# A change to a kernel

A Trainium2 kernel in raw Bass. Each change is traced through the code before it is run; then its result is given, and at the end why.

## The inputs

From the reference program:

~~~python
kernel_name = 'mk_adaln_ffn_d2_seqx_r8_380e8b'
~~~

The reference program's inputs, by name, type and shape:

~~~text
x: float32 [128, 32, 512]
cond_128: float32 [128, 128]
fside_S_0: float32 [32]
L0_cond_W0: float32 [128, 128]
L0_cond_b0: float32 [128]
L0_cond_W1: float32 [128, 128]
L0_cond_b1: float32 [128]
L0_cond_W2: float32 [128, 8]
L0_cond_b2: float32 [8]
L0_cond_weight: float32 [8, 32, 32, 1]
L0_cond_bias_k: float32 [8, 32]
L0_ffn_W_base: float32 [512, 512]
L0_ffn_b_base: float32 [512]
L0_ffn_lora_A: float32 [16, 8, 512]
L0_ffn_lora_B: float32 [16, 512, 8]
L0_ffn_router_W: float32 [16, 512]
L0_ffn_router_b: float32 [16]
L0_ffn_domain_prior: float32 [16]
L0_ffn_active: int32 [4]
L1_cond_weight: float32 [32, 8, 9]
L1_cond_c_weight: float32 [32, 128]
L1_ffn_base_W: float32 [512, 512]
L1_ffn_gate_W: float32 [28, 512]
L1_ffn_lora_A: float32 [28, 8, 512]
L1_ffn_lora_B: float32 [28, 512, 8]
~~~

## The kernel

This version passes the check below. Parts that the changes do not touch are left out, as marked.

~~~python
import numpy as np
import concourse.bass as bass
from concourse import mybir
from contextlib import ExitStack
P = 128
BATCH, CH, D = 128, 32, 512
BT = P // CH
NT = BATCH // BT
HC = D // P
NPH, NQ = 4, D // 4
GROUPS, GC, TAPS = 4, 8, 9
CG = BT * GROUPS
WIN = 12
KIM = WIN * GC
NQP = NQ + 2
E0, ACT0, R = 16, 4, 8
L0N = ACT0 * R
Z0N = L0N + ACT0
E1 = 28
L1N = E1 * R
H1N = L1N + E1
HB = L1N // 2
K1 = HB + 1
K0 = 3 * L0N + 5
MK = 8
SCALING = 2.0
EPS = 1e-12
UNROLL, LAG = 4, 2
C_COND, C_W0, C_W1, C_W2, C_B2, C_B0, C_B1, C_FS, C_CW = 0, 128, 256, 384, 392, 400, 401, 402, 403
C_END = C_CW + CH
class Tile:
    def __init__(self, i, c):
        self.i, self.c = i, c
    def __add__(self, n):
        return Tile(self.i, self.c + n)
    def n(self):
        return self.c if self.i is None else self.i * UNROLL + self.c
    def mod(self, m):
        return self.c % m
    def over(self, m):
        return self.c // m if self.i is None else self.i * (UNROLL // m) + self.c // m
    def live(self):
        return self.i is not None or 0 <= self.c < NT
def steps(engine, step, first, last, loop_from, loops):
    for c in range(first, loop_from):
        step(Tile(None, c))
    with engine.Fori(0, loops) as i:
        for u in range(UNROLL):
            step(Tile(i, loop_from + u))
    for c in range(loop_from + loops * UNROLL, last + 1):
        step(Tile(None, c))
def build(nc, x, pack, kw, experts, router, active, b_base, w0, w1, a1, b1, wc, out):
    f32, f32r, i32, u32 = mybir.dt.float32, mybir.dt.float32r, mybir.dt.int32, mybir.dt.uint32
    ALU = mybir.AluOpType
    ACT = mybir.ActivationFunctionType
    X = mybir.AxisListType.X
    ctx = ExitStack()
    with ctx:
        def sb(name, shape, dt=f32):
            return ctx.enter_context(nc.sbuf_tensor(name, shape, dt))
        def pb(name):
            return ctx.enter_context(nc.psum_tensor(name, [P, 512], f32))
        def sem(name):
            return ctx.enter_context(nc.semaphore(name))
        scratch = nc.dram_tensor("x1_scratch", (NT, P, NPH, NQP), f32, kind="Internal").ap()
# ... lines 66 to 76 left out
        w0_hi = sb("w0_hi", [P, HC, Z0N + D], f32r)
        w0_lo = sb("w0_lo", [P, HC, Z0N + D], f32r)
        w1_hi = sb("w1_hi", [P, HC, D], f32r)
        w1_lo = sb("w1_lo", [P, HC, D], f32r)
        a1_hi = sb("a1_hi", [P, HC, H1N], f32r)
        a1_lo = sb("a1_lo", [P, HC, H1N], f32r)
        b0_round = sb("b0_round", [K0, D], f32r)
        b0_stack = sb("b0_stack", [K0, D], f32r)
        b1_hi = sb("b1_hi", [K1, 2, D], f32r)
        b1_lo = sb("b1_lo", [K1, 2, D], f32r)
        mix = sb("mix", [P, NT, P])
        ident = sb("ident", [P, P])
# ... lines 89 to 103 left out
        a0_sum = sb("a0_sum", [P, Z0N])
# ... lines 105 to 115 left out
        beta0 = sb("beta0", [P, NT])
        beta1 = sb("beta1", [P, NT])
        beta5 = sb("beta5", [P, NT, 5])
# ... lines 119 to 136 left out
        g0t = sb("g0t", [K0, P], f32r)
        x1 = sb("x1", [P, 4, NPH, NQP])
        win = sb("win", [KIM, 2, CG, NQ])
        cv = sb("cv", [P, D])
        c1_hi = sb("c1_hi", [P, NPH, P], f32r)
        c1_lo = sb("c1_lo", [P, NPH, P], f32r)
# ... lines 143 to 154 left out
        g1 = sb("g1", [P, 2, K1])
        g1t_hi = sb("g1t_hi", [K1, 2, P], f32r)
        g1t_lo = sb("g1t_lo", [K1, 2, P], f32r)
        y_sb = sb("y_sb", [P, 2, D])
        p_y0ab = ctx.enter_context(nc.psum_tensor("p_y0ab", [P, 2 * 512], f32))
        p_y0a, p_y0b = p_y0ab[:, 0:512], p_y0ab[:, 512:1024]
        p_c0, p_g = pb("p_c0"), pb("p_g")
        p_cv, p_c1, p_h1, p_y1 = pb("p_cv"), pb("p_c1"), pb("p_h1"), pb("p_y1")
        p_g1t = p_g[0:K1, 0:2 * P].rearrange("p (a n) -> p a n", a=2)
        p_g0t = p_g[0:K0, 2 * P:3 * P]
        NY = D // 2
# ... lines 166 to 172 left out
        y_stored = [sem(f"y_stored{n}") for n in range(2)]
        zeroed_id, ident_done, ones_done, picks_zeroed = sem("zeroed_id"), sem("ident_done"), sem("ones_done"), sem("picks_zeroed")
        picks_done, iotas_done, mix_zeroed, x1_padded = sem("picks_done"), sem("iotas_done"), sem("mix_zeroed"), sem("x1_padded")
        g1_padded, lomask_0, lomask_1, lomask_2, lomask_done = sem("g1_padded"), sem("lomask_0"), sem("lomask_1"), sem("lomask_2"), sem("lomask_done")
# ... lines 177 to 180 left out
        beta1_mm, beta1_done, beta0_mm, beta0_done = sem("beta1_mm"), sem("beta1_done"), sem("beta0_mm"), sem("beta0_done")
        mix_mm, mix_act_done, mix_dve_done = sem("mix_mm"), sem("mix_act_done"), sem("mix_dve_done")
        w0_pairs_done, w0_sum_done, w1_pairs_done, w1_sum_done = sem("w0_pairs_done"), sem("w0_sum_done"), sem("w1_pairs_done"), sem("w1_sum_done")
        a1_pairs_done, a1_sum_done, a0_sum_done = sem("a1_pairs_done"), sem("a1_sum_done"), sem("a0_sum_done")
        iota_e_done, act8_done, sel_zeroed, sel_done, sel_r_done = sem("iota_e_done"), sem("act8_done"), sem("sel_zeroed"), sem("sel_done"), sem("sel_r_done")
        a0_mm, a0_hi_done, a0_lo_done = sem("a0_mm"), sem("a0_hi_done"), sem("a0_lo_done")
        w0_hi_done, w0_lo_done = sem("w0_hi_done"), sem("w0_lo_done")
        w1_hi_done, w1_lo_done = sem("w1_hi_done"), sem("w1_lo_done")
        a1_hi_done, a1_lo_done = sem("a1_hi_done"), sem("a1_lo_done")
        b0_mm, b0_round_done, b0_done = sem("b0_mm"), sem("b0_round_done"), sem("b0_done")
# ... lines 191 to 193 left out
        rs1_mm, rs1_done = sem("rs1_mm"), sem("rs1_done")
        beta5_ones, beta5_hi, beta5_lo, beta5_done = sem("beta5_ones"), sem("beta5_hi"), sem("beta5_lo"), sem("beta5_done")
        eps_done = sem("eps_done")
        cv_mm, cv_done = sem("cv_mm"), sem("cv_done")
        c0_mm, c0_hi_done, c0_lo_done = sem("c0_mm"), sem("c0_hi_done"), sem("c0_lo_done")
        z0_mm, z0_done, z0_nmax_done, z0_exp_done = sem("z0_mm"), sem("z0_done"), sem("z0_nmax_done"), sem("z0_exp_done")
        z0_rec_done, alpha_done, g0_done, g0_hi_done = sem("z0_rec_done"), sem("alpha_done"), sem("g0_done"), sem("g0_hi_done")
        g0_lo_done, g0_beta_done = sem("g0_lo_done"), sem("g0_beta_done")
        g0_tr, g0t_done, y0_mm, x1_done = sem("g0_tr"), sem("g0t_done"), sem("y0_mm"), sem("x1_done")
        c1_tr, c1_hi_done, c1_lo_done = sem("c1_tr"), sem("c1_hi_done"), sem("c1_lo_done")
        h1_mm, logits_done, h1_done, top_done, top_i_done, ntop_done = sem("h1_mm"), sem("logits_done"), sem("h1_done"), sem("top_done"), sem("top_i_done"), sem("ntop_done")
        top_f_done, t_exp_done, t_rec_done, prob_done = sem("top_f_done"), sem("t_exp_done"), sem("t_rec_done"), sem("prob_done")
        gate_a_done, gate_b_done, gate_done, g1_done, g1_beta_done = sem("gate_a_done"), sem("gate_b_done"), sem("gate_done"), sem("g1_done"), sem("g1_beta_done")
        g1_tr, g1t_hi_done, g1t_lo_done = sem("g1_tr"), sem("g1t_hi_done"), sem("g1t_lo_done")
        y1_mm, y_done = sem("y1_mm"), sem("y_done")
        x_v = x.rearrange("(t b) c h -> t (b c) h", b=BT)
        out_v = out.rearrange("(t b) c h -> t (b c) h", b=BT)
        windows = scratch.rearrange("t (a i) f q -> t (i f) a q", i=GC)
        block = ctx.enter_context(nc.Block())
        def after(eng, semaphore, tile, ahead=0):
            t = tile + ahead
            if t.live():
                eng.wait_ge(semaphore, t.n() + 1)
        def after_dma(eng, semaphores, tile, ahead=0, count=16):
            t = tile + ahead
            if t.live():
                m = len(semaphores)
                eng.wait_ge(semaphores[t.mod(m)], (t.over(m) + 1) * count)
        p_beta1, p_beta0, p_vrow, p_rs0 = p_c1[:, 0:NT], p_cv[:, 0:NT], p_g[:, 0:ACT0], p_c1[:, 0:Z0N]
        def mix_blocks(tiles, n, b):
            rows = slice(b * CH, (b + 1) * CH)
            return (mix[rows, tiles, b * CH + n:(b + 1) * CH:BT],
                    p_y0ab[n * CH:(n + 1) * CH, :].rearrange("p (m t b) -> p t b m", b=BT, t=NT)[:, tiles, b])
        MIX_PARTS = (slice(0, UNROLL), slice(UNROLL, NT))
        @block.sync
        def _(sp):
# ... lines 230 to 233 left out
            sp.dma_start(kw_sb[:], kw).then_inc(ld_kw, 16)
            sp.dma_start(w0_sb[:], w0.rearrange("p (c d) -> p c d", c=HC)).then_inc(ld_w0, 16)
            sp.dma_start(x_sb[:, 0, :], x_v[0]).then_inc(x_loaded[0], 16)
            sp.dma_start(a1_sb[:], a1.rearrange("p (c n) -> p c n", c=HC)).then_inc(ld_a1, 16)
            sp.dma_start(bb_sb[:], b_base).then_inc(ld_bb, 16)
            sp.dma_start(w1_sb[:], w1.rearrange("p (c d) -> p c d", c=HC)).then_inc(ld_w1, 16)
            sp.dma_start(x_sb[:, 1, :], x_v[1]).then_inc(x_loaded[1], 16)
            sp.dma_start(b1_sb[:], b1.rearrange("p (a d) -> p a d", a=2)).then_inc(ld_b1, 16)
            sp.dma_start(wc_sb[:], wc.rearrange("k (g n) -> k g n", g=GROUPS)).then_inc(ld_wc, 16)
            def step(s):
                if (s + -1).live():
                    v = s + -1
                    after_dma(sp, x1_stored, v)
                    after(sp, cv_mm, v, -2)
                    for j in range(WIN // NPH):
                        rows = slice(j * NPH * GC, (j + 1) * NPH * GC)
                        sp.dma_start(win[rows, v.mod(2)], windows[v.n()][:, :, j:j + NQ]).then_inc(win_loaded[v.mod(2)], 16)
                if (s + 2).live() and (s.i is not None or s.c >= 0):
                    after(sp, x1_done, s, -2)
                    sp.dma_start(x_sb[:, (s + 2).mod(4), :], x_v[(s + 2).n()]).then_inc(x_loaded[(s + 2).mod(4)], 16)
                if (s + -3).live():
                    v = s + -3
                    after(sp, y_done, v)
                    sp.dma_start(out_v[v.n()], y_sb[:, v.mod(2), :]).then_inc(y_stored[v.mod(2)], 16)
                if s.live():
                    after(sp, x1_done, s)
                    sp.dma_start(scratch[s.n()], x1[:, s.mod(4)]).then_inc(x1_stored[s.mod(4)], 16)
# ... lines 261 to 264 left out
        def _(pool):
# ... lines 266 to 294 left out
            def step(s):
                if s.live():
                    if s.i is None and s.c == 0:
                        pool.wait_ge(beta5_done, 1)
                    after(pool, g0_tr, s, -1)
                    pool.tensor_copy(g0s[:, 3 * L0N:K0], beta5[:, s.n(), :]).then_inc(g0_beta_done, 1)
                if s.i is None and s.c == 1:
                    pool.wait_ge(w1_hi_done, 1)
                    pool.tensor_tensor(w1_lo[:], w1_sb[:], w1_hi[:].bitcast(f32), ALU.subtract).then_inc(w1_lo_done, 1)
                if (s + -LAG).live():
                    v = s + -LAG
                    if v.i is None and v.c == 0:
                        pool.wait_ge(beta1_done, BT)
                    after(pool, g1_tr, v, -1)
                    pool.tensor_copy(g1[:, 1, HB:K1], beta1[:, bass.ds(v.n(), 1)]).then_inc(g1_beta_done, 1)
            steps(pool, step, 0, NT + 1, 3, 7)
        @block.scalar
        def _(act):
            act.wait_ge(eps_done, 1)
            nc.scalar.activation(vcol[:], vcol2[:], ACT.Ln).then_inc(vlog_done, 1)
            act.wait_ge(u1_mm, 1)
            nc.scalar.activation(m1[:], p_c0[:, 0:P], ACT.Gelu, bias=pack_sb[:, C_B0:C_B0 + 1]).then_inc(m1_done, 1)
            act.wait_ge(u2_mm, 1)
            nc.scalar.activation(m2[:], p_c0[:, 0:P], ACT.Gelu, bias=pack_sb[:, C_B1:C_B1 + 1]).then_inc(m2_done, 1)
            act.wait_ge(am_max_done, 1)
            nc.scalar.activation(am_exp[:], am[:], ACT.Exp, bias=am_max[:], accum_out=am_sum[:]).then_inc(am_exp_done, 1)
            act.wait_ge(ld_w0, 16)
            nc.scalar.copy(w0_hi[:, :, Z0N:Z0N + D], w0_sb[:]).then_inc(w0_hi_done, 1)
            act.wait_ge(mix_zeroed, 1)
            act.wait_ge(mix_mm, 1)
            for tiles in MIX_PARTS:
                for n in range(BT // 2):
                    for b in range(BT):
                        nc.scalar.copy(*mix_blocks(tiles, n, b)).then_inc(mix_act_done, 1)
            def step(s):
                if s.live():
                    after(act, z0_nmax_done, s)
                    nc.scalar.activation(z0_exp[:], z0[:, L0N:Z0N], ACT.Exp, bias=z0_nmax[:],
                                         accum_out=z0_sum[:]).then_inc(z0_exp_done, 1)
                if (s + -LAG).live():
                    after(act, cv_mm, s, -LAG)
                    nc.scalar.copy(cv[:], p_cv[:]).then_inc(cv_done, 1)
                if (s + 1).live():
                    t = s + 1
                    after(act, c0_mm, t)
                    nc.scalar.copy(c0_hi[:, t.mod(2), :], p_c0[:]).then_inc(c0_hi_done, 1)
                if s.i is None and s.c == 0:
                    act.wait_ge(b0_mm, 1)
                    nc.scalar.copy(b0_round[:], p_y1[0:K0, :]).then_inc(b0_round_done, 1)
                if s.live():
                    after(act, g0_tr, s)
                    nc.scalar.copy(g0t[:], p_g0t).then_inc(g0t_done, 1)
                if (s + -3).live():
                    after(act, g1_tr, s, -3)
                    nc.scalar.copy(g1t_hi[:], p_g1t).then_inc(g1t_hi_done, 1)
                if (s + -LAG).live():
                    after(act, c1_tr, s, -LAG)
                    nc.scalar.copy(c1_hi[:].rearrange("p r (a o) -> p a r o", o=GC),
                                   p_c1[:].rearrange("p (a r o) -> p a r o", r=NPH, o=GC)).then_inc(c1_hi_done, 1)
                if s.i is None and s.c == -1:
                    act.wait_ge(a0_mm, 1)
                    nc.scalar.copy(w0_hi[:, :, 0:Z0N], p_h1[:, 0:HC * Z0N].rearrange("p (c n) -> p c n", c=HC)).then_inc(a0_hi_done, 1)
                    act.wait_ge(ld_a1, 16)
                    nc.scalar.copy(a1_hi[:], a1_sb[:]).then_inc(a1_hi_done, 1)
                    act.wait_ge(ld_w1, 16)
                    nc.scalar.copy(w1_hi[:], w1_sb[:]).then_inc(w1_hi_done, 1)
                if s.i is None and s.c == 0:
                    for a in range(2):
                        act.wait_ge(b1_mm, a + 1)
                        nc.scalar.copy(b1_hi[:, a, :], (p_cv, p_h1)[a][0:K1, :]).then_inc(b1_hi_done, 1)
                if (s + -LAG).live():
                    after(act, ntop_done, s, -LAG)
                    nc.scalar.activation(t_exp[:], top[:, 0:2], ACT.Exp, bias=ntop[:],
                                         accum_out=t_sum[:]).then_inc(t_exp_done, 1)
            steps(act, step, -1, NT + 2, 3, 7)
        @block.vector
        def _(dve):
            V = nc.vector
# ... lines 373 to 380 left out
            V.memset(pick_rs1[:, HB:K1], 1.0).then_inc(picks_done, 1)
            V.memset(beta5[:, :, 3:5], 1.0).then_inc(beta5_ones, 1)
            dve.wait_ge(ld_rt, 16)
            V.tensor_scalar(vcol2[:], rt_sb[:, D + 1:D + 2], EPS, None, ALU.add).then_inc(eps_done, 1)
            dve.wait_ge(ld_act, 16)
            dve.wait_ge(iotas_done, 3)
# ... lines 387 to 394 left out
            dve.wait_ge(am_mm, 1)
            V.tensor_tensor(am[:], p_g[:, 0:MK], pack_sb[:, C_B2:C_B2 + MK], ALU.add).then_inc(am_done, 1)
            dve.wait_ge(am_done, 1)
            V.tensor_reduce(am_max[:], am[:], X, ALU.max, negate=True).then_inc(am_max_done, 1)
            dve.wait_ge(beta1_mm, 1)
            V.tensor_scalar(beta1[:], p_beta1, pack_sb[:, C_FS:C_FS + 1], None, ALU.add).then_inc(beta1_done, BT)
            dve.wait_ge(am_exp_done, 1)
            V.reciprocal(am_rec[:], am_sum[:]).then_inc(am_rec_done, 1)
# ... lines 403 to 407 left out
            dve.wait_ge(vlog_done, 1)
            V.tensor_tensor(vmat[:, 0:1], vcol[:], rt_sb[:, D:D + 1], ALU.add).then_inc(vcol2_done, 1)
            dve.wait_ge(vcol2_done, 1)
            V.tensor_copy(vmat[:, 1:P], vmat[:, 0:1].to_broadcast([E0, P - 1])).then_inc(vmat_done, 1)
            dve.wait_ge(w0_hi_done, 1)
            V.tensor_tensor(w0_lo[:, :, Z0N:Z0N + D], w0_sb[:], w0_hi[:, :, Z0N:Z0N + D].bitcast(f32),
                            ALU.subtract).then_inc(w0_lo_done, 1)
            dve.wait_ge(mix_zeroed, 1)
            dve.wait_ge(mix_mm, 1)
            for tiles in MIX_PARTS:
                for n in range(BT // 2, BT):
                    for b in range(BT):
                        V.tensor_copy(*mix_blocks(tiles, n, b)).then_inc(mix_dve_done, 1)
            def step(s):
                if s.live():
                    after(dve, z0_mm, s)
                    if s.i is None and s.c == 0:
                        dve.wait_ge(z_add_done, 1)
                    V.tensor_tensor(z0[:], p_y0a[:, 0:Z0N], z_add[:, s.n(), :], ALU.add).then_inc(z0_done, 1)
                    after(dve, z0_done, s)
                    V.tensor_reduce(z0_nmax[:], z0[:, L0N:Z0N], X, ALU.max, negate=True).then_inc(z0_nmax_done, 1)
                    after(dve, z0_exp_done, s)
                    V.reciprocal(z0_rec[:], z0_sum[:]).then_inc(z0_rec_done, 1)
# ... lines 431 to 439 left out
                    after(dve, g0_hi_done, s)
                    V.tensor_tensor(g0s[:, L0N:2 * L0N], g0[:], g0s[:, 0:L0N], ALU.subtract).then_inc(g0_lo_done, 1)
                if (s + 1).live():
                    t = s + 1
                    after(dve, c0_hi_done, t)
                    V.tensor_tensor(c0_lo[:, t.mod(2), :], p_c0[:], c0_hi[:, t.mod(2), :].bitcast(f32),
                                    ALU.subtract).then_inc(c0_lo_done, 1)
                if s.i is None and s.c == 0:
                    dve.wait_ge(b0_round_done, 1)
                    dve.wait_ge(lomask_done, 1)
                    V.scalar_tensor_tensor(b0_stack[:], b0_round[:].bitcast(f32), minus_lo_row[0:K0], p_y1[0:K0, :],
                                           ALU.mult, ALU.add).then_inc(b0_done, 1)
                if (s + -3).live():
                    after(dve, g1t_hi_done, s, -3)
                    V.tensor_tensor(g1t_lo[:], p_g1t, g1t_hi[:].bitcast(f32), ALU.subtract).then_inc(g1t_lo_done, 1)
                if (s + -LAG).live():
                    after(dve, c1_hi_done, s, -LAG)
                    V.tensor_tensor(c1_lo[:].rearrange("p r (a o) -> p a r o", o=GC),
                                    p_c1[:].rearrange("p (a r o) -> p a r o", r=NPH, o=GC),
                                    c1_hi[:].bitcast(f32).rearrange("p r (a o) -> p a r o", o=GC),
                                    ALU.subtract).then_inc(c1_lo_done, 1)
                if (s + -3).live():
                    v = s + -3
                    after(dve, y1_mm, v)
                    after_dma(dve, y_stored, v, -2)
                    V.tensor_tensor(y_sb[:, v.mod(2), :].rearrange("p (q f) -> p f q", f=NPH),
                                    p_y1[:].rearrange("p (f q) -> p f q", f=NPH), x1[:, v.mod(4), :, 1:1 + NQ],
                                    ALU.add).then_inc(y_done, 1)
                if s.live():
                    after(dve, y0_mm, s)
                    after_dma(dve, x1_stored, s, -4)
                    for n in range(2):
                        phases = slice(n * NPH // 2, (n + 1) * NPH // 2)
                        last = V.tensor_tensor(x1[:, s.mod(4), phases, 1:1 + NQ], p_y0[n].rearrange("p (f q) -> p f q", q=NQ),
                                               x_sb[:, s.mod(4), :].rearrange("p (q f) -> p f q", f=NPH)[:, phases, :], ALU.add)
                    last.then_inc(x1_done, 1)
                if s.i is None and s.c == -1:
                    dve.wait_ge(a0_mm, 1)
                    dve.wait_ge(a0_hi_done, 1)
                    V.tensor_reduce(a0_sum[:], p_h1[:, 0:HC * Z0N].rearrange("p (c n) -> p n c", c=HC), X, ALU.add).then_inc(a0_sum_done, 1)
                    V.tensor_tensor(w0_lo[:, :, 0:Z0N], p_h1[:, 0:HC * Z0N].rearrange("p (c n) -> p c n", c=HC),
                                    w0_hi[:, :, 0:Z0N].bitcast(f32), ALU.subtract).then_inc(a0_lo_done, 1)
                    dve.wait_ge(beta0_mm, 1)
                    V.tensor_copy(beta0[:], p_beta0).then_inc(beta0_done, 1)
                    dve.wait_ge(beta0_done, 1)
                    V.tensor_copy(beta5[:, :, 0].bitcast(f32r), beta0[:]).then_inc(beta5_hi, 1)
                    dve.wait_ge(beta5_hi, 1)
                    V.tensor_tensor(beta5[:, :, 1], beta0[:], beta5[:, :, 0], ALU.subtract).then_inc(beta5_lo, 1)
                    dve.wait_ge(beta5_lo, 1)
                    dve.wait_ge(beta5_ones, 1)
                    V.tensor_copy(beta5[:, :, 2], beta5[:, :, 0]).then_inc(beta5_done, 1)
                    dve.wait_ge(rs0_mm, 1)
                    V.tensor_copy(rs0[:], p_rs0).then_inc(rs0_done, 1)
                    dve.wait_ge(rs0_done, 1)
                    V.tensor_tensor(z_add[:], rs0[:].unsqueeze(1).to_broadcast([P, NT, Z0N]),
                                    beta0[:].unsqueeze(2).to_broadcast([P, NT, Z0N]), ALU.mult).then_inc(z_mul_done, 1)
                    dve.wait_ge(vrow_mm, 1)
                    V.tensor_copy(vrow[:], p_vrow).then_inc(vrow_done, 1)
                    dve.wait_ge(z_mul_done, 1)
                    dve.wait_ge(vrow_done, 1)
                    V.tensor_tensor(z_add[:, :, L0N:Z0N], z_add[:, :, L0N:Z0N],
                                    vrow[:].unsqueeze(1).to_broadcast([P, NT, ACT0]), ALU.add).then_inc(z_add_done, 1)
                    dve.wait_ge(a1_hi_done, 1)
                    V.tensor_tensor(a1_lo[:], a1_sb[:], a1_hi[:].bitcast(f32), ALU.subtract).then_inc(a1_lo_done, 1)
                if s.i is None and s.c == 0:
                    dve.wait_ge(rs1_mm, 1)
                    V.tensor_copy(rs1[:], p_c1[:, 0:H1N]).then_inc(rs1_done, 1)
                    for a in range(2):
                        dve.wait_ge(b1_hi_done, a + 1)
                        V.tensor_tensor(b1_lo[:, a, :], (p_cv, p_h1)[a][0:K1, :], b1_hi[:, a, :].bitcast(f32),
                                        ALU.subtract).then_inc(b1_lo_done, 1)
                if (s + -LAG).live():
                    v = s + -LAG
                    after(dve, h1_mm, v)
                    if v.i is None and v.c == 0:
                        dve.wait_ge(rs1_done, 1)
                        dve.wait_ge(beta1_done, BT)
                        dve.wait_ge(iota_e_done, 1)
                    beta = beta1[:, bass.ds(v.n(), 1)]
# ... lines 519 to 521 left out
                    V.scalar_tensor_tensor(h1[:, 0:L1N], rs1[:, 0:L1N], beta, p_h1[:, 0:L1N],
                                           ALU.mult, ALU.add).then_inc(h1_done, 1)
                    V.max(top[:], h1[:, L1N:H1N]).then_inc(top_done, 1)
                    after(dve, top_done, v)
                    V.tensor_scalar(ntop[:], top[:, 0:1], -1.0, None, ALU.mult).then_inc(ntop_done, 1)
                    V.max_index(top_i[:], top[:], h1[:, L1N:H1N]).then_inc(top_i_done, 1)
                    after(dve, top_i_done, v)
                    V.tensor_copy(top_f[:], top_i[:, 0:2]).then_inc(top_f_done, 1)
# ... lines 530 to 538 left out
                    after(dve, gate_b_done, v)
                    V.tensor_tensor(gate[:], gate_a[:], gate_b[:], ALU.add).then_inc(gate_done, 1)
                    after(dve, gate_done, v)
                    after(dve, h1_done, v)
                    after(dve, g1_tr, v, -1)
                    V.tensor_tensor(g1[:, :, 0:HB].rearrange("p a (e r) -> p a e r", r=R),
                                    h1[:, 0:L1N].rearrange("p (a e r) -> p a e r", a=2, r=R),
                                    gate[:].rearrange("p (a e) -> p a e", a=2).unsqueeze(3).to_broadcast([P, 2, E1 // 2, R]),
                                    ALU.mult).then_inc(g1_done, 1)
            dve.wait_ge(x1_padded, 2)
            steps(dve, step, -1, NT + 2, 3, 7)
        @block.tensor
        def _(pe):
            mm = nc.tensor.matmul
            def hi_passes(psum, operands, start):
                for n, (lhs_hi, _, rhs_hi, rhs_lo) in enumerate(operands):
                    mm(psum, lhs_hi, rhs_hi, start=start and n == 0, stop=False)
                    mm(psum, lhs_hi, rhs_lo, start=False, stop=False)
            def lo_passes(psum, operands, stop):
                for n, (_, lhs_lo, rhs_hi, _) in enumerate(operands):
                    last = mm(psum, lhs_lo, rhs_hi, start=False, stop=stop and n == len(operands) - 1)
                return last
            def active_rows(chunks):
                for c in chunks:
                    mm(p_h1[:, c * Z0N:c * Z0N + L0N], exp_sb[:, 0, c * P:(c + 1) * P], sel[:, 0:L0N], start=True, stop=True)
                    last = mm(p_h1[:, c * Z0N + L0N:(c + 1) * Z0N], rt_sb[:, c * P:(c + 1) * P], sel_r[:], start=True, stop=True)
                return last
            pe.wait_ge(ld_pack, 16)
            cond = pack_sb[:, C_COND:C_COND + BATCH]
            mm(p_c0[:, 0:P], pack_sb[:, C_W0:C_W0 + P], cond, start=True, stop=True).then_inc(u1_mm, 1)
            by_batch = [slice(b * CH, (b + 1) * CH) for b in range(BT)]
            for b in range(BT):
                last = mm(p_beta1[by_batch[b]], pack_sb[:, C_CW:C_CW + CH],
                          cond.rearrange("p (t b) -> p b t", b=BT)[:, b, :], start=True, stop=True)
            last.then_inc(beta1_mm, 1)
            pe.wait_ge(m1_done, 1)
            mm(p_c0[:, 0:P], pack_sb[:, C_W1:C_W1 + P], m1[:], start=True, stop=True).then_inc(u2_mm, 1)
            pe.wait_ge(m2_done, 1)
            mm(p_g[:, 0:MK], m2[:], pack_sb[:, C_W2:C_W2 + MK], start=True, stop=True).then_inc(am_mm, 1)
# ... lines 578 to 583 left out
            pe.wait_ge(att_done, 1)
            nc.tensor.transpose(p_g[0:MK, 0:BATCH], att[:], ident[:]).then_inc(att_t_mm, 1)
            pe.wait_ge(ld_kw, 16)
            pe.wait_ge(att_t_done, 1)
            for m in range(CH // BT):
                last = mm(p_y0ab[:, m * BATCH:(m + 1) * BATCH], kw_sb[:, m * BT * CH:(m + 1) * BT * CH], att_t[:],
                          start=True, stop=True)
            last.then_inc(mix_mm, 1)
            for b in range(BT):
                last = mm(p_beta0[by_batch[b]], kw_sb[:, CH * CH:CH * CH + CH],
                          att_t[:].rearrange("k (t b) -> k b t", b=BT)[:, b, :], start=True, stop=True)
            last.then_inc(beta0_mm, 1)
            active_rows(range(HC // 2, HC)).then_inc(a0_mm, 1)
            pe.wait_ge(vmat_done, 1)
            mm(p_vrow, vmat[:], sel_r[:], start=True, stop=True).then_inc(vrow_mm, 1)
            def step(s):
                c0_pairs = [(c0_hi[:, s.mod(2), c * P:(c + 1) * P], c0_lo[:, s.mod(2), c * P:(c + 1) * P]) for c in range(HC)]
                def other_half():
                    other = [(*c0_pairs[c], w0_hi[:, c, Z0N + NY:Z0N + D], w0_lo[:, c, Z0N + NY:Z0N + D]) for c in range(HC)]
                    hi_passes(p_y0[1], other, True)
                    lo_passes(p_y0[1], other, False)
                if s.live():
                    after(pe, c0_lo_done, s)
                if s.i is None and s.c == 0:
                    pe.wait_ge(w0_lo_done, 1)
                    pe.wait_ge(mix_act_done, BT * BT)
                    pe.wait_ge(mix_dve_done, BT * BT)
                    pe.wait_ge(a0_lo_done, 1)
                if s.live():
                    after(pe, x1_done, s, -1)
                    first = [(*c0_pairs[c], w0_hi[:, c, 0:Z0N + NY], w0_lo[:, c, 0:Z0N + NY]) for c in range(HC)]
                    hi_passes(p_y0a[:, 0:Z0N + NY], first, True)
                    lo_passes(p_y0a[:, 0:Z0N + NY], first, True).then_inc(z0_mm, 1)
                if (s + -LAG).live():
                    v = s + -LAG
                    after_dma(pe, win_loaded, v, 0, 16 * (WIN // NPH))
                    after(pe, cv_done, v, -1)
                    if v.i is None and v.c == 0:
                        pe.wait_ge(ld_wc, 16)
                        pe.wait_ge(b1_hi_done, 2)
                        pe.wait_ge(b1_lo_done, 2)
                    for g in range(GROUPS):
                        last = mm(p_cv[g * CH:(g + 1) * CH, :], wc_sb[:, g, :],
                                  win[:, v.mod(2)].rearrange("p (b g) q -> p g b q", g=GROUPS)[:, g], start=True, stop=True)
                    last.then_inc(cv_mm, 1)
                if (s + 1).live():
                    t = s + 1
                    after_dma(pe, x_loaded, t)
                    if t.i is None and t.c in (0, 1):
                        pe.wait_ge(mix_act_done, (t.c + 1) * BT * BT // 2)
                        pe.wait_ge(mix_dve_done, (t.c + 1) * BT * BT // 2)
                    after(pe, c0_lo_done, s)
                    for c in range(HC):
                        cols = slice(c * P, (c + 1) * P)
                        last = mm(p_c0[:, cols], x_sb[:, t.mod(4), cols], mix[:, t.n(), :], start=True, stop=True)
                    last.then_inc(c0_mm, 1)
                if s.i is None and s.c == -1:
                    pe.wait_ge(a0_sum_done, 1)
                    pe.wait_ge(beta1_done, BT)
                    mm(p_rs0, ones[:], a0_sum[:], start=True, stop=True).then_inc(rs0_mm, 1)
                    mm(p_y1[0:K0, :], sel[:], exp_sb[:, 1, :], start=True, stop=False)
                if s.i is None and s.c == 0:
                    pe.wait_ge(w0_sum_done, 1)
                    pe.wait_ge(picks_done, 3)
                    pe.wait_ge(ld_bb, 16)
                    mm(p_y1[0:K0, :], pick_rs0[:], w0_sum[:], start=False, stop=False)
                    mm(p_y1[0:K0, :], pick_bias[:], bb_sb[:], start=False, stop=True).then_inc(b0_mm, 1)
                if (s + -LAG).live():
                    v = s + -LAG
                    after(pe, cv_done, v)
                    after(pe, c1_lo_done, v, -1)
                    if v.i is None and v.c == 0:
                        pe.wait_ge(rs1_done, 1)
                    for b in range(BT):
                        cols = slice(b * P, (b + 1) * P)
                        last = nc.tensor.transpose(p_c1[:, cols], cv[:, cols], ident[:])
                    last.then_inc(c1_tr, 1)
                if (s + -3).live():
                    v = s + -3
                    after(pe, g1_done, v)
                    after(pe, g1_beta_done, v)
                    after(pe, g1t_lo_done, v, -1)
                    after(pe, g0t_done, s, -1)
                    if v.i is None and v.c == 0:
                        pe.wait_ge(g1_padded, 1)
                    for a in range(2):
                        last = nc.tensor.transpose(p_g1t[:, a, :], g1[:, a, :], ident[:])
                    last.then_inc(g1_tr, 1)
                if s.live() and not (s + -LAG).live():
                    other_half()
                if s.live():
                    after(pe, g0_lo_done, s)
                    after(pe, g0_beta_done, s)
                    after(pe, g0t_done, s, -1)
                    if s.i is None and s.c == 0:
                        pe.wait_ge(vrow_done, 1)
                    nc.tensor.transpose(p_g0t, g0s[:], ident[:]).then_inc(g0_tr, 1)
                if s.live() and (s + -LAG).live():
                    other_half()
                if (s + -3).live():
                    ranks = [(g1t_hi[:, a, :], g1t_lo[:, a, :], b1_hi[:, a, :], b1_lo[:, a, :]) for a in range(2)]
                    after(pe, g1t_hi_done, s, -3)
                    hi_passes(p_y1[:], ranks, False)
                    after(pe, g1t_lo_done, s, -3)
                    lo_passes(p_y1[:], ranks, True).then_inc(y1_mm, 1)
                if s.i is None and s.c == 0:
                    pe.wait_ge(a1_sum_done, 1)
                    pe.wait_ge(rs0_done, 1)
                    mm(p_c1[:, 0:H1N], ones[:], a1_sum[:], start=True, stop=True).then_inc(rs1_mm, 1)
                if s.live():
                    after(pe, g0t_done, s)
                    if s.i is None and s.c == 0:
                        pe.wait_ge(b0_done, 1)
                    mm(p_y0[0], g0t[:], b0_stack[:, 0:NY], start=False, stop=True, skip_group_check=True)
                    last = mm(p_y0[1], g0t[:], b0_stack[:, NY:D], start=False, stop=True)
                    last.then_inc(y0_mm, 1)
                if s.i is None and s.c == 0:
                    pe.wait_ge(ld_b1, 16)
                    pe.wait_ge(beta0_done, 1)
                    mm(p_cv[0:K1, :], ident[0:HB, 0:K1], b1_sb[:, 0, :], start=True, stop=True).then_inc(b1_mm, 1)
                    pe.wait_ge(w1_sum_done, 1)
                    mm(p_h1[0:K1, :], ident[0:HB, 0:K1], b1_sb[:, 1, :], start=True, stop=False)
                    mm(p_h1[0:K1, :], pick_rs1[:], w1_sum[:], start=False, stop=True).then_inc(b1_mm, 1)
                if (s + -LAG).live():
                    v = s + -LAG
                    lows = [(c1_hi[:, c, :], c1_lo[:, c, :], a1_hi[:, c, :], a1_lo[:, c, :]) for c in range(HC)]
                    full = [(c1_hi[:, c, :], c1_lo[:, c, :], w1_hi[:, c, :], w1_lo[:, c, :]) for c in range(HC)]
                    after(pe, c1_hi_done, v)
                    if v.i is None and v.c == 0:
                        pe.wait_ge(a1_lo_done, 1)
                    after(pe, h1_done, v, -1)
                    hi_passes(p_h1[:, 0:H1N], lows, True)
                    after(pe, c1_lo_done, v)
                    lo_passes(p_h1[:, 0:H1N], lows, True).then_inc(h1_mm, 1)
                    after(pe, y_done, v, -1)
                    if v.i is None and v.c == 0:
                        pe.wait_ge(b0_done, 1)
                        pe.wait_ge(w1_lo_done, 1)
                    hi_passes(p_y1[:], full, True)
                    lo_passes(p_y1[:], full, False)
            steps(pe, step, -1, NT + 2, 3, 7)
def by_phase(a):
    return np.ascontiguousarray(a.reshape(*a.shape[:-1], NQ, NPH).swapaxes(-1, -2)).reshape(a.shape)
def lay_out(i):
    f = np.float32
    pack = np.zeros((P, C_END), f)
# ... lines 730 to 736 left out
    pack[:, C_FS] = np.tile(i["fside_S_0"], BT)
# ... lines 738 to 759 left out
def kernel(**inputs):
    import concourse.bacc as bacc
    from concourse.bass_utils import run_bass_kernel_spmd
    arrays = lay_out({k: np.asarray(v) for k, v in inputs.items()})
    nc = bacc.Bacc("TRN2", target_bir_lowering=False, num_devices=1)
    args = {n: nc.dram_tensor(f"in_{n}", a.shape, mybir.dt.from_np(a.dtype), kind="ExternalInput").ap()
            for n, a in arrays.items()}
    out = nc.dram_tensor("out", (BATCH, CH, D), mybir.dt.float32, kind="ExternalOutput").ap()
    build(nc, out=out, **args)
    r = run_bass_kernel_spmd(nc, [{f"in_{n}": a for n, a in arrays.items()}], core_ids=[0])
    return r.results[0]["out"]
~~~

## The check

Each version is built for the chip and then run in the instruction-level simulator with its race detector on. The run must end, and the outputs must be finite and agree with the reference within bounds. A version can fail by a data race, a semaphore race, a deadlock, NaN or inf, wrong values, a read of memory that it has not written, or a refusal by the build. The simulator fills memory that was never written with NaN and refuses most reads of bytes that still belong to an earlier tile.

## Change 1, to the kernel above

~~~diff
--- before.py
+++ after.py
@@ -210,6 +210,10 @@
         out_v = out.rearrange("(t b) c h -> t (b c) h", b=BT)
         windows = scratch.rearrange("t (a i) f q -> t (i f) a q", i=GC)
         block = ctx.enter_context(nc.Block())
+        def is_last(tile):
+            return tile.i is None and tile.c == NT - 1
+        def y1_bank(tile):
+            return p_c0[:] if is_last(tile) else p_y1[:]
         def after(eng, semaphore, tile, ahead=0):
             t = tile + ahead
             if t.live():
@@ -326,14 +330,16 @@
                 for n in range(BT // 2):
                     for b in range(BT):
                         nc.scalar.copy(*mix_blocks(tiles, n, b)).then_inc(mix_act_done, 1)
+            act.wait_ge(a0_mm, 1)
+            nc.scalar.copy(w0_hi[:, :, 0:Z0N], p_h1[:, 0:HC * Z0N].rearrange("p (c n) -> p c n", c=HC)).then_inc(a0_hi_done, 1)
             def step(s):
+                if (s + -LAG).live():
+                    after(act, cv_mm, s, -LAG)
+                    nc.scalar.copy(cv[:], p_cv[:]).then_inc(cv_done, 1)
                 if s.live():
                     after(act, z0_nmax_done, s)
                     nc.scalar.activation(z0_exp[:], z0[:, L0N:Z0N], ACT.Exp, bias=z0_nmax[:],
                                          accum_out=z0_sum[:]).then_inc(z0_exp_done, 1)
-                if (s + -LAG).live():
-                    after(act, cv_mm, s, -LAG)
-                    nc.scalar.copy(cv[:], p_cv[:]).then_inc(cv_done, 1)
                 if (s + 1).live():
                     t = s + 1
                     after(act, c0_mm, t)
@@ -341,9 +347,6 @@
                 if s.i is None and s.c == 0:
                     act.wait_ge(b0_mm, 1)
                     nc.scalar.copy(b0_round[:], p_y1[0:K0, :]).then_inc(b0_round_done, 1)
-                if s.live():
-                    after(act, g0_tr, s)
-                    nc.scalar.copy(g0t[:], p_g0t).then_inc(g0t_done, 1)
                 if (s + -3).live():
                     after(act, g1_tr, s, -3)
                     nc.scalar.copy(g1t_hi[:], p_g1t).then_inc(g1t_hi_done, 1)
@@ -351,9 +354,10 @@
                     after(act, c1_tr, s, -LAG)
                     nc.scalar.copy(c1_hi[:].rearrange("p r (a o) -> p a r o", o=GC),
                                    p_c1[:].rearrange("p (a r o) -> p a r o", r=NPH, o=GC)).then_inc(c1_hi_done, 1)
+                if s.live():
+                    after(act, g0_tr, s)
+                    nc.scalar.copy(g0t[:], p_g0t).then_inc(g0t_done, 1)
                 if s.i is None and s.c == -1:
-                    act.wait_ge(a0_mm, 1)
-                    nc.scalar.copy(w0_hi[:, :, 0:Z0N], p_h1[:, 0:HC * Z0N].rearrange("p (c n) -> p c n", c=HC)).then_inc(a0_hi_done, 1)
                     act.wait_ge(ld_a1, 16)
                     nc.scalar.copy(a1_hi[:], a1_sb[:]).then_inc(a1_hi_done, 1)
                     act.wait_ge(ld_w1, 16)
@@ -418,7 +422,27 @@
                 for n in range(BT // 2, BT):
                     for b in range(BT):
                         V.tensor_copy(*mix_blocks(tiles, n, b)).then_inc(mix_dve_done, 1)
+            dve.wait_ge(a0_mm, 1)
+            dve.wait_ge(a0_hi_done, 1)
+            V.tensor_reduce(a0_sum[:], p_h1[:, 0:HC * Z0N].rearrange("p (c n) -> p n c", c=HC), X, ALU.add).then_inc(a0_sum_done, 1)
+            V.tensor_tensor(w0_lo[:, :, 0:Z0N], p_h1[:, 0:HC * Z0N].rearrange("p (c n) -> p c n", c=HC),
+                            w0_hi[:, :, 0:Z0N].bitcast(f32), ALU.subtract).then_inc(a0_lo_done, 1)
+            dve.wait_ge(beta0_mm, 1)
+            V.tensor_copy(beta0[:], p_beta0).then_inc(beta0_done, 1)
+            dve.wait_ge(beta0_done, 1)
+            V.tensor_copy(beta5[:, :, 0].bitcast(f32r), beta0[:]).then_inc(beta5_hi, 1)
+            dve.wait_ge(beta5_hi, 1)
+            V.tensor_tensor(beta5[:, :, 1], beta0[:], beta5[:, :, 0], ALU.subtract).then_inc(beta5_lo, 1)
+            dve.wait_ge(beta5_lo, 1)
+            dve.wait_ge(beta5_ones, 1)
+            V.tensor_copy(beta5[:, :, 2], beta5[:, :, 0]).then_inc(beta5_done, 1)
             def step(s):
+                def output(v):
+                    after(dve, y1_mm, v)
+                    after_dma(dve, y_stored, v, -2)
+                    V.tensor_tensor(y_sb[:, v.mod(2), :].rearrange("p (q f) -> p f q", f=NPH),
+                                    y1_bank(v).rearrange("p (f q) -> p f q", f=NPH), x1[:, v.mod(4), :, 1:1 + NQ],
+                                    ALU.add).then_inc(y_done, 1)
                 if s.live():
                     after(dve, z0_mm, s)
                     if s.i is None and s.c == 0:
@@ -458,13 +482,8 @@
                                     p_c1[:].rearrange("p (a r o) -> p a r o", r=NPH, o=GC),
                                     c1_hi[:].bitcast(f32).rearrange("p r (a o) -> p a r o", o=GC),
                                     ALU.subtract).then_inc(c1_lo_done, 1)
-                if (s + -3).live():
-                    v = s + -3
-                    after(dve, y1_mm, v)
-                    after_dma(dve, y_stored, v, -2)
-                    V.tensor_tensor(y_sb[:, v.mod(2), :].rearrange("p (q f) -> p f q", f=NPH),
-                                    p_y1[:].rearrange("p (f q) -> p f q", f=NPH), x1[:, v.mod(4), :, 1:1 + NQ],
-                                    ALU.add).then_inc(y_done, 1)
+                if (s + -3).live() and not is_last(s + -LAG):
+                    output(s + -3)
                 if s.live():
                     after(dve, y0_mm, s)
                     after_dma(dve, x1_stored, s, -4)
@@ -474,20 +493,6 @@
                                                x_sb[:, s.mod(4), :].rearrange("p (q f) -> p f q", f=NPH)[:, phases, :], ALU.add)
                     last.then_inc(x1_done, 1)
                 if s.i is None and s.c == -1:
-                    dve.wait_ge(a0_mm, 1)
-                    dve.wait_ge(a0_hi_done, 1)
-                    V.tensor_reduce(a0_sum[:], p_h1[:, 0:HC * Z0N].rearrange("p (c n) -> p n c", c=HC), X, ALU.add).then_inc(a0_sum_done, 1)
-                    V.tensor_tensor(w0_lo[:, :, 0:Z0N], p_h1[:, 0:HC * Z0N].rearrange("p (c n) -> p c n", c=HC),
-                                    w0_hi[:, :, 0:Z0N].bitcast(f32), ALU.subtract).then_inc(a0_lo_done, 1)
-                    dve.wait_ge(beta0_mm, 1)
-                    V.tensor_copy(beta0[:], p_beta0).then_inc(beta0_done, 1)
-                    dve.wait_ge(beta0_done, 1)
-                    V.tensor_copy(beta5[:, :, 0].bitcast(f32r), beta0[:]).then_inc(beta5_hi, 1)
-                    dve.wait_ge(beta5_hi, 1)
-                    V.tensor_tensor(beta5[:, :, 1], beta0[:], beta5[:, :, 0], ALU.subtract).then_inc(beta5_lo, 1)
-                    dve.wait_ge(beta5_lo, 1)
-                    dve.wait_ge(beta5_ones, 1)
-                    V.tensor_copy(beta5[:, :, 2], beta5[:, :, 0]).then_inc(beta5_done, 1)
                     dve.wait_ge(rs0_mm, 1)
                     V.tensor_copy(rs0[:], p_rs0).then_inc(rs0_done, 1)
                     dve.wait_ge(rs0_done, 1)
@@ -545,6 +550,8 @@
                                     h1[:, 0:L1N].rearrange("p (a e r) -> p a e r", a=2, r=R),
                                     gate[:].rearrange("p (a e) -> p a e", a=2).unsqueeze(3).to_broadcast([P, 2, E1 // 2, R]),
                                     ALU.mult).then_inc(g1_done, 1)
+                if is_last(s + -LAG):
+                    output(s + -3)
             dve.wait_ge(x1_padded, 2)
             steps(dve, step, -1, NT + 2, 3, 7)
         @block.tensor
@@ -602,20 +609,7 @@
                     other = [(*c0_pairs[c], w0_hi[:, c, Z0N + NY:Z0N + D], w0_lo[:, c, Z0N + NY:Z0N + D]) for c in range(HC)]
                     hi_passes(p_y0[1], other, True)
                     lo_passes(p_y0[1], other, False)
-                if s.live():
-                    after(pe, c0_lo_done, s)
-                if s.i is None and s.c == 0:
-                    pe.wait_ge(w0_lo_done, 1)
-                    pe.wait_ge(mix_act_done, BT * BT)
-                    pe.wait_ge(mix_dve_done, BT * BT)
-                    pe.wait_ge(a0_lo_done, 1)
-                if s.live():
-                    after(pe, x1_done, s, -1)
-                    first = [(*c0_pairs[c], w0_hi[:, c, 0:Z0N + NY], w0_lo[:, c, 0:Z0N + NY]) for c in range(HC)]
-                    hi_passes(p_y0a[:, 0:Z0N + NY], first, True)
-                    lo_passes(p_y0a[:, 0:Z0N + NY], first, True).then_inc(z0_mm, 1)
-                if (s + -LAG).live():
-                    v = s + -LAG
+                def conv(v):
                     after_dma(pe, win_loaded, v, 0, 16 * (WIN // NPH))
                     after(pe, cv_done, v, -1)
                     if v.i is None and v.c == 0:
@@ -626,6 +620,62 @@
                         last = mm(p_cv[g * CH:(g + 1) * CH, :], wc_sb[:, g, :],
                                   win[:, v.mod(2)].rearrange("p (b g) q -> p g b q", g=GROUPS)[:, g], start=True, stop=True)
                     last.then_inc(cv_mm, 1)
+                def transpose_c1(v):
+                    after(pe, cv_done, v)
+                    after(pe, c1_lo_done, v, -1)
+                    if v.i is None and v.c == 0:
+                        pe.wait_ge(rs1_done, 1)
+                    for b in range(BT):
+                        cols = slice(b * P, (b + 1) * P)
+                        last = nc.tensor.transpose(p_c1[:, cols], cv[:, cols], ident[:])
+                    last.then_inc(c1_tr, 1)
+                def transpose_g1(v):
+                    after(pe, g1_done, v)
+                    after(pe, g1_beta_done, v)
+                    after(pe, g1t_lo_done, v, -1)
+                    after(pe, g0t_done, s, -1)
+                    if v.i is None and v.c == 0:
+                        pe.wait_ge(g1_padded, 1)
+                    for a in range(2):
+                        last = nc.tensor.transpose(p_g1t[:, a, :], g1[:, a, :], ident[:])
+                    last.then_inc(g1_tr, 1)
+                def low_rank_1(v):
+                    ranks = [(g1t_hi[:, a, :], g1t_lo[:, a, :], b1_hi[:, a, :], b1_lo[:, a, :]) for a in range(2)]
+                    after(pe, g1t_hi_done, v)
+                    hi_passes(y1_bank(v), ranks, False)
+                    after(pe, g1t_lo_done, v)
+                    lo_passes(y1_bank(v), ranks, True).then_inc(y1_mm, 1)
+                def lows_1(v):
+                    lows = [(c1_hi[:, c, :], c1_lo[:, c, :], a1_hi[:, c, :], a1_lo[:, c, :]) for c in range(HC)]
+                    after(pe, c1_hi_done, v)
+                    after(pe, h1_done, v, -1)
+                    if v.i is None and v.c == 0:
+                        pe.wait_ge(a1_lo_done, 1)
+                    hi_passes(p_h1[:, 0:H1N], lows, True)
+                    after(pe, c1_lo_done, v)
+                    lo_passes(p_h1[:, 0:H1N], lows, True).then_inc(h1_mm, 1)
+                def base_1(v, between=lambda: None):
+                    full = [(c1_hi[:, c, :], c1_lo[:, c, :], w1_hi[:, c, :], w1_lo[:, c, :]) for c in range(HC)]
+                    if v.i is None and v.c == 0:
+                        pe.wait_ge(b0_done, 1)
+                        pe.wait_ge(w1_lo_done, 1)
+                    elif not is_last(v):
+                        after(pe, y_done, v, -1)
+                    hi_passes(y1_bank(v), full, True)
+                    between()
+                    lo_passes(y1_bank(v), full, False)
+                if s.live():
+                    after(pe, c0_lo_done, s)
+                if s.i is None and s.c == 0:
+                    pe.wait_ge(w0_lo_done, 1)
+                    pe.wait_ge(mix_act_done, BT * BT)
+                    pe.wait_ge(mix_dve_done, BT * BT)
+                    pe.wait_ge(a0_lo_done, 1)
+                if s.live():
+                    after(pe, x1_done, s, -1)
+                    first = [(*c0_pairs[c], w0_hi[:, c, 0:Z0N + NY], w0_lo[:, c, 0:Z0N + NY]) for c in range(HC)]
+                    hi_passes(p_y0a[:, 0:Z0N + NY], first, True)
+                    lo_passes(p_y0a[:, 0:Z0N + NY], first, True).then_inc(z0_mm, 1)
                 if (s + 1).live():
                     t = s + 1
                     after_dma(pe, x_loaded, t)
@@ -648,44 +698,25 @@
                     pe.wait_ge(ld_bb, 16)
                     mm(p_y1[0:K0, :], pick_rs0[:], w0_sum[:], start=False, stop=False)
                     mm(p_y1[0:K0, :], pick_bias[:], bb_sb[:], start=False, stop=True).then_inc(b0_mm, 1)
+                if (s + -3).live() and not is_last(s + -3):
+                    transpose_g1(s + -3)
                 if (s + -LAG).live():
-                    v = s + -LAG
-                    after(pe, cv_done, v)
-                    after(pe, c1_lo_done, v, -1)
-                    if v.i is None and v.c == 0:
-                        pe.wait_ge(rs1_done, 1)
-                    for b in range(BT):
-                        cols = slice(b * P, (b + 1) * P)
-                        last = nc.tensor.transpose(p_c1[:, cols], cv[:, cols], ident[:])
-                    last.then_inc(c1_tr, 1)
-                if (s + -3).live():
-                    v = s + -3
-                    after(pe, g1_done, v)
-                    after(pe, g1_beta_done, v)
-                    after(pe, g1t_lo_done, v, -1)
-                    after(pe, g0t_done, s, -1)
-                    if v.i is None and v.c == 0:
-                        pe.wait_ge(g1_padded, 1)
-                    for a in range(2):
-                        last = nc.tensor.transpose(p_g1t[:, a, :], g1[:, a, :], ident[:])
-                    last.then_inc(g1_tr, 1)
-                if s.live() and not (s + -LAG).live():
+                    transpose_c1(s + -LAG)
+                if s.live():
                     other_half()
-                if s.live():
                     after(pe, g0_lo_done, s)
                     after(pe, g0_beta_done, s)
                     after(pe, g0t_done, s, -1)
+                    after(pe, g1t_lo_done, s, -3)
                     if s.i is None and s.c == 0:
                         pe.wait_ge(vrow_done, 1)
                     nc.tensor.transpose(p_g0t, g0s[:], ident[:]).then_inc(g0_tr, 1)
-                if s.live() and (s + -LAG).live():
-                    other_half()
-                if (s + -3).live():
-                    ranks = [(g1t_hi[:, a, :], g1t_lo[:, a, :], b1_hi[:, a, :], b1_lo[:, a, :]) for a in range(2)]
-                    after(pe, g1t_hi_done, s, -3)
-                    hi_passes(p_y1[:], ranks, False)
-                    after(pe, g1t_lo_done, s, -3)
-                    lo_passes(p_y1[:], ranks, True).then_inc(y1_mm, 1)
+                if (s + -LAG).live() and is_last(s + -LAG):
+                    lows_1(s + -LAG)
+                    low_rank_1(s + -3)
+                    base_1(s + -LAG, lambda: transpose_g1(s + -LAG))
+                elif (s + -3).live():
+                    low_rank_1(s + -3)
                 if s.i is None and s.c == 0:
                     pe.wait_ge(a1_sum_done, 1)
                     pe.wait_ge(rs0_done, 1)
@@ -704,23 +735,12 @@
                     pe.wait_ge(w1_sum_done, 1)
                     mm(p_h1[0:K1, :], ident[0:HB, 0:K1], b1_sb[:, 1, :], start=True, stop=False)
                     mm(p_h1[0:K1, :], pick_rs1[:], w1_sum[:], start=False, stop=True).then_inc(b1_mm, 1)
-                if (s + -LAG).live():
-                    v = s + -LAG
-                    lows = [(c1_hi[:, c, :], c1_lo[:, c, :], a1_hi[:, c, :], a1_lo[:, c, :]) for c in range(HC)]
-                    full = [(c1_hi[:, c, :], c1_lo[:, c, :], w1_hi[:, c, :], w1_lo[:, c, :]) for c in range(HC)]
-                    after(pe, c1_hi_done, v)
-                    if v.i is None and v.c == 0:
-                        pe.wait_ge(a1_lo_done, 1)
-                    after(pe, h1_done, v, -1)
-                    hi_passes(p_h1[:, 0:H1N], lows, True)
-                    after(pe, c1_lo_done, v)
-                    lo_passes(p_h1[:, 0:H1N], lows, True).then_inc(h1_mm, 1)
-                    after(pe, y_done, v, -1)
-                    if v.i is None and v.c == 0:
-                        pe.wait_ge(b0_done, 1)
-                        pe.wait_ge(w1_lo_done, 1)
-                    hi_passes(p_y1[:], full, True)
-                    lo_passes(p_y1[:], full, False)
+                if (s + -LAG).live() and not is_last(s + -LAG):
+                    lows_1(s + -LAG)
+                if (s + -1).live():
+                    conv(s + -1)
+                if (s + -LAG).live() and not is_last(s + -LAG):
+                    base_1(s + -LAG)
             steps(pe, step, -1, NT + 2, 3, 7)
 def by_phase(a):
     return np.ascontiguousarray(a.reshape(*a.shape[:-1], NQ, NPH).swapaxes(-1, -2)).reshape(a.shape)
~~~

### Trace

1. The diff, hunk by hunk.
 - Helpers `is_last` and `y1_bank`: tile 31 (NT = 32) uses `p_c0`, the others `p_y1`.
 - Act: the `a0_hi_done` copy (`p_h1` to `w0_hi[:, :, 0:Z0N]`) moves before the steps. `cv` copy moves to the top of the step. `g0t` copy moves after `c1_hi`.
 - DVE: the a0_sum, a0_lo, beta0 and beta5 block moves before the steps. `output(v)` is factored out, and for tile 30 it runs at the end of step 33.
 - PE: blocks become functions. `conv` serves s-1 late in step s. `transpose_g1` precedes `transpose_c1`. `other_half` always precedes the g0 transpose, which gains a `g1t_lo_done` wait. Step 33 has its own order.

2. Trip ranges. `steps(..., -1, NT + 2, 3, 7)` gives static -1..2, loop 3..30, static 31..34. Tile 31 is s-LAG at s=33 (LAG = 2) and s-3 at s=34, both static. Inside the loop `is_last` is false; the largest s-2 there is 28. No trip misclassifies.

3. Preamble, Act. Can `act.wait_ge(a0_mm, 1)` block a producer of a0_mm? PE issues a0_mm after mix_mm and beta0_mm, which need `att_t_done` and loads; Act's share, `am_exp_done`, and w0_hi come earlier on Act. Lines 578 to 583, where other active rows are presumably issued, are left out, but the old code also needed a0_mm at step -1. The next `p_h1` write is b1 at s=0, after PE has waited `a0_lo_done`. No cycle.

4. Preamble, DVE. It waits a0_mm, a0_hi_done (Act now issues this before its steps), then beta0_mm. The `a0_hi_done` wait also keeps Act and DVE reads of bank `p_h1` apart. The Trainium skill's PSUM page makes even two readers of one bank collide, so that matters. `beta5_ones` is incremented earlier on the same queue. The chained beta waits travelled with their instructions. PE's rs0 matmul still waits `a0_sum_done` and `beta1_done`; b1's write of `p_cv` still waits `beta0_done`.

5. `conv(s-1)`. At s=1, v=0: it waits `win_loaded` 48, no cv_done, ld_wc, `b1_hi_done` 2 and `b1_lo_done` 2. Those come from Act and DVE step 0, after PE step 0's b1_mm. Sync step 1 loads windows of tile 0 after x1_stored, stored at its step 0. At s=10, v=9: `cv_done` for 8 comes from Act step 10's top, which needs cv_mm(8) from PE step 9. At s=32, v=31 is the last; Act step 33 reads it. Counts per slot: tile 9 waits (4+1)*48 on slot 1, as the three 16s per tile give.
 
6. Is `cv` overwritten early? Act writes cv(9) after cv_mm(9), in PE step 10. transpose_c1(8) is earlier in that same step, and the Trainium skill's TensorE page says matmuls complete in program order. So the increment covers the reader. The window slot of tile 9 is reloaded for 11 only after cv_mm(9).

7. Act's new first wait, cv_mm(s-2), precedes z0_exp(s). Can PE be short of that because it waits for Act step s? Conv(8) in PE step 9 needs the window of 8, hence x1(8), from DVE step 8, plus cv_done(7) from Act step 9. PE step 9's other needs from Act before conv, such as g0t_done(9) and c1_hi(7), are Act step 9 or earlier. No Act step 10 item is required.

8. Bank `p_g`: p_g1t and p_g0t share it. Order in step 10: transpose_g1(7) waits `g0t_done` for 9 and `g1t_lo_done` for 6. Act copies g1t_hi(7), DVE g1t_lo(7); only then, by the new `after(pe, g1t_lo_done, s, -3)`, does PE transpose g0. Act's g0t copy follows g0_tr. So no PE write or second reader meets a reader. Deadlock? g1t_lo(7) on DVE follows g0_lo(10) and c0_lo(11), whose PE inputs are earlier in step 10; Act's g1t_hi follows z0_exp and c0_hi. Act's c1_hi(8) stands before g0t, and c1_tr(8) is issued before g0_tr. The chain runs forward.

9. `other_half` earlier. It writes `p_y0[1]`, whose definition falls in lines 166 to 172, left out. The printed p_y0a use takes 36+256 = 292 columns, and 256 more would exceed 512. Already in the old steps 0 and 1 it was issued before the g0 wait while DVE read z0. Previous readers of its target are closed by `x1_done` of s-1 at the head.

10. `lows_1` and `base_1`. At s=2, v=0: lows_1 waits a1_lo_done; the b1 readers of p_h1 were closed by conv(0) one step earlier. base_1(0) waits b0_done, so p_y1's seed readers are done. Middle: base_1(8) at s=10 waits y_done(7); DVE's output(7) at step 10 needs from PE only y1_mm(7), issued earlier. c1_hi(9) is written after c1_tr(9), behind base_1(8) on PE.

11. Step 33 on PE: transpose_g1(30), transpose_c1(31), lows_1(31), low_rank_1(30) into p_y1, base_1(31) hi passes into p_c0 with start, transpose_g1(31), lo passes. Is p_c0 free? Last c0_mm is tile 31 at step 30; its Act and DVE readers are closed by `after(pe, c0_lo_done, s)` at s=31. The group in p_c0 stays intact, since the transposes write p_g, another bank.

12. Wait for g1_done(31) between the passes. DVE step 33: g1t_lo(30), c1_lo(31), h1(31) from lows_1(31), gates with t_exp from Act step 33, g1 after g1_tr(30), all available. Pool's last step, 33, supplies g1_beta(31). In transpose_g1 `g0t_done` for 32 is skipped as not live; g0t(31) was already awaited at step 31. g1t_hi and g1t_lo of 30 were read by low_rank_1(30) before g1_tr(31), so step 34's Act and DVE overwrite safely.

13. Outputs. Step 33 DVE: the early output is skipped, the late one gives tile 30, needing y1_mm 31, issued before base_1(31). Step 34: output(31) reads p_c0 after low_rank_1(31) wrote it with start False. y_done goes 31, 32; no tile is lost or doubled. Sync's step 33 store of 30 merely waits longer. x1 slots 2 and 3 (tiles 30, 31) receive no later write. The p_y1 read of tile 30 overlaps only p_c0 and p_g writes.

14. Weighing: no fault followed from any step. The riskiest new access is the g0 transpose into `p_g` after g1t readers, closed by `after(pe, g1t_lo_done, s, -3)`; next is tile 31 in p_c0, closed by the `c0_lo_done` wait at s=31. The forecast is that the version passes.

Verdict before the run: it passes the check (chance of passing: 92 in 100).

### Result

The version passed the check.

## Why change 1 passed

A near version failed with a data race:

~~~text
PsumBankConflict: PSUM bank conflict (core 0): PE WRITE(p_g) and the earlier DVE READ(p_g) both use PSUM bank 3, partitions 0-31, and nothing orders them: the earlier instruction is DVE instruction #109 and engine PE is only synchronized with DVE instructions through #107.
Prior Instruction I-847 : DVE TensorTensor wait:S[g1t_hi_done]>=R[DVE_tmp_844] out=[dt.float32r@g1t_lo_set:[[256, 113], [1, 256]]] in=[dt.float32@p_g_set:[[512, 113], [1, 256]], dt.float32@g1t_hi_set:[[256, 113], [1, 256]]] op=AluOpType.subtract  update:S[g1t_lo_done]++1
[cut]
~~~

From that version to this one:

~~~diff
--- before.py
+++ after.py
@@ -708,4 +708,5 @@
                     after(pe, g0_beta_done, s)
                     after(pe, g0t_done, s, -1)
+                    after(pe, g1t_lo_done, s, -3)
                     if s.i is None and s.c == 0:
                         pe.wait_ge(vrow_done, 1)
~~~

The place most easily broken is bank `p_g`, which holds both `p_g1t` (columns 0 to 255) and `p_g0t` (columns 256 to 383). Before the change, Act copied `g0t`, after `g0_tr`, and only then `g1t_hi`; DVE's `g1t_lo` waits on `g1t_hi_done`. Both `g1t` readers therefore came after PE's `g0` transpose. The change puts Act's `g0t` copy behind `g1t_hi` and `c1_hi`, so that order is gone. `after(pe, g1t_lo_done, s, -3)` replaces it: PE writes `p_g0t` only when `g1t_lo` of tile s-3, and so `g1t_hi`, is done.

The near version lacks just that line. Its message names the pair: DVE's subtract with output `g1t_lo_set` reading `p_g`, and a PE write to `p_g`, "nothing orders them". PE was synchronized with DVE only through #107, likely the `g0_lo_done` increment; `c0_lo` and then `g1t_lo`, #109, follow it on DVE.

The columns are disjoint, yet the rule in the message, and in the Trainium skill's PSUM page, goes by bank and partitions.

The wait closes no cycle: before `g1t_lo`, DVE needs only PE work issued ahead of that wait, in that step or an earlier one. In step 33, tile 31's sum sits in `p_c0`, whose last readers PE awaited through `c0_lo_done` at s=31.

The trace in hindsight. The forecast was right. Step 8 decided it: it put `p_g1t` and `p_g0t` in one bank, quoted `after(pe, g1t_lo_done, s, -3)` as what separates the `g0` transpose from both readers, and followed the new wait for a cycle. Step 14 then named the line whose absence the near run punishes. Step 9 rested partly on left-out lines, the definition of `p_y0[1]`; steps 3 and 12 touched left-out lines for the other active rows and the gates. The pass settles, for the simulator, the open doubts on the earlier `other_half`, the wait inside `base_1` for tile 31, and the moved `conv`. What a chip does is not run.

To carry over. When one engine's reads of a shared PSUM bank are reordered, check which waits had ordered the other engine's write to that bank only through the old read order, even if the columns are disjoint, and whether a new wait replaces them without a cycle.
